# Rebalanced split and whole steps, deeper h buffers and a reordered load, turn and relu schedule in the fused interaction layers and tower

A Trainium2 kernel in raw Bass, reviewed for correctness before it was run.

## The reference

~~~python
import numpy as np
import jax
import jax.numpy as jnp
def _softmax(x, axis=-1):
    return jax.nn.softmax(x, axis=axis)
def _gelu(x):
    return jax.nn.gelu(x, approximate=True)
def _silu(x):
    return jax.nn.silu(x)
def _sigmoid(x):
    return jax.nn.sigmoid(x)
def _layernorm(x, axis=-1, eps=1e-05):
    m = jnp.mean(x, axis=axis, keepdims=True)
    v = jnp.var(x, axis=axis, keepdims=True)
    return (x - m) / jnp.sqrt(v + eps)
def _scatter_add(tgt, idx, src, axis=0):
    return tgt.at[idx].add(src)
def _segment_sum(src, seg, n):
    return jax.ops.segment_sum(src, seg, n)
kernel_name = 'mk_dlrm_tower_d1_rec_r8_6dd591'
def setup_inputs(seed: int=0):
    np.random.seed(seed)
    _w = jnp.asarray
    def _rec_inputs():
        import jax
        import jax.numpy as jnp
        _tk = jax.random.key(seed)
        dense_ctx = jax.random.normal(jax.random.fold_in(_tk, 190), (2048, 16), jnp.float32)
        ids = jnp.stack([jax.random.randint(jax.random.fold_in(_tk, 200 + f), (2048,), 0, v, jnp.int32) for f, v in enumerate([1000, 1000, 1250, 125000, 1250, 1000, 1250, 1000, 12500, 1000, 1000, 1250, 12500, 1250, 1000, 12500, 125000, 125000, 12500, 12500, 125000, 125000, 1000, 12500, 12500, 125000, 125000, 12500, 125000, 1250, 12500, 12500, 1000, 1000, 125000, 12500, 125000, 1250, 125000])], axis=1)
        tbl_0 = 0.05 * jax.random.normal(jax.random.fold_in(_tk, 500 + 0), (1000, 16), jnp.float32)
        tbl_1 = 0.05 * jax.random.normal(jax.random.fold_in(_tk, 500 + 1), (1000, 16), jnp.float32)
        tbl_2 = 0.05 * jax.random.normal(jax.random.fold_in(_tk, 500 + 2), (1250, 16), jnp.float32)
        tbl_3 = 0.05 * jax.random.normal(jax.random.fold_in(_tk, 500 + 3), (125000, 16), jnp.float32)
        tbl_4 = 0.05 * jax.random.normal(jax.random.fold_in(_tk, 500 + 4), (1250, 16), jnp.float32)
        tbl_5 = 0.05 * jax.random.normal(jax.random.fold_in(_tk, 500 + 5), (1000, 16), jnp.float32)
        tbl_6 = 0.05 * jax.random.normal(jax.random.fold_in(_tk, 500 + 6), (1250, 16), jnp.float32)
        tbl_7 = 0.05 * jax.random.normal(jax.random.fold_in(_tk, 500 + 7), (1000, 16), jnp.float32)
        tbl_8 = 0.05 * jax.random.normal(jax.random.fold_in(_tk, 500 + 8), (12500, 16), jnp.float32)
        tbl_9 = 0.05 * jax.random.normal(jax.random.fold_in(_tk, 500 + 9), (1000, 16), jnp.float32)
        tbl_10 = 0.05 * jax.random.normal(jax.random.fold_in(_tk, 500 + 10), (1000, 16), jnp.float32)
        tbl_11 = 0.05 * jax.random.normal(jax.random.fold_in(_tk, 500 + 11), (1250, 16), jnp.float32)
        tbl_12 = 0.05 * jax.random.normal(jax.random.fold_in(_tk, 500 + 12), (12500, 16), jnp.float32)
        tbl_13 = 0.05 * jax.random.normal(jax.random.fold_in(_tk, 500 + 13), (1250, 16), jnp.float32)
        tbl_14 = 0.05 * jax.random.normal(jax.random.fold_in(_tk, 500 + 14), (1000, 16), jnp.float32)
        tbl_15 = 0.05 * jax.random.normal(jax.random.fold_in(_tk, 500 + 15), (12500, 16), jnp.float32)
        tbl_16 = 0.05 * jax.random.normal(jax.random.fold_in(_tk, 500 + 16), (125000, 16), jnp.float32)
        tbl_17 = 0.05 * jax.random.normal(jax.random.fold_in(_tk, 500 + 17), (125000, 16), jnp.float32)
        tbl_18 = 0.05 * jax.random.normal(jax.random.fold_in(_tk, 500 + 18), (12500, 16), jnp.float32)
        tbl_19 = 0.05 * jax.random.normal(jax.random.fold_in(_tk, 500 + 19), (12500, 16), jnp.float32)
        tbl_20 = 0.05 * jax.random.normal(jax.random.fold_in(_tk, 500 + 20), (125000, 16), jnp.float32)
        tbl_21 = 0.05 * jax.random.normal(jax.random.fold_in(_tk, 500 + 21), (125000, 16), jnp.float32)
        tbl_22 = 0.05 * jax.random.normal(jax.random.fold_in(_tk, 500 + 22), (1000, 16), jnp.float32)
        tbl_23 = 0.05 * jax.random.normal(jax.random.fold_in(_tk, 500 + 23), (12500, 16), jnp.float32)
        tbl_24 = 0.05 * jax.random.normal(jax.random.fold_in(_tk, 500 + 24), (12500, 16), jnp.float32)
        tbl_25 = 0.05 * jax.random.normal(jax.random.fold_in(_tk, 500 + 25), (125000, 16), jnp.float32)
        tbl_26 = 0.05 * jax.random.normal(jax.random.fold_in(_tk, 500 + 26), (125000, 16), jnp.float32)
        tbl_27 = 0.05 * jax.random.normal(jax.random.fold_in(_tk, 500 + 27), (12500, 16), jnp.float32)
        tbl_28 = 0.05 * jax.random.normal(jax.random.fold_in(_tk, 500 + 28), (125000, 16), jnp.float32)
        tbl_29 = 0.05 * jax.random.normal(jax.random.fold_in(_tk, 500 + 29), (1250, 16), jnp.float32)
        tbl_30 = 0.05 * jax.random.normal(jax.random.fold_in(_tk, 500 + 30), (12500, 16), jnp.float32)
        tbl_31 = 0.05 * jax.random.normal(jax.random.fold_in(_tk, 500 + 31), (12500, 16), jnp.float32)
        tbl_32 = 0.05 * jax.random.normal(jax.random.fold_in(_tk, 500 + 32), (1000, 16), jnp.float32)
        tbl_33 = 0.05 * jax.random.normal(jax.random.fold_in(_tk, 500 + 33), (1000, 16), jnp.float32)
        tbl_34 = 0.05 * jax.random.normal(jax.random.fold_in(_tk, 500 + 34), (125000, 16), jnp.float32)
        tbl_35 = 0.05 * jax.random.normal(jax.random.fold_in(_tk, 500 + 35), (12500, 16), jnp.float32)
        tbl_36 = 0.05 * jax.random.normal(jax.random.fold_in(_tk, 500 + 36), (125000, 16), jnp.float32)
        tbl_37 = 0.05 * jax.random.normal(jax.random.fold_in(_tk, 500 + 37), (1250, 16), jnp.float32)
        tbl_38 = 0.05 * jax.random.normal(jax.random.fold_in(_tk, 500 + 38), (125000, 16), jnp.float32)
        _rk = jax.random.fold_in(_tk, 7)
        W_top1 = 0.0693375 * jax.random.normal(jax.random.fold_in(_tk, 801), (208, 512), jnp.float32)
        W_top2 = 0.0441942 * jax.random.normal(jax.random.fold_in(_tk, 802), (512, 256), jnp.float32)
        W_top3 = 0.0625 * jax.random.normal(jax.random.fold_in(_tk, 803), (256, 1), jnp.float32)
        b_top1 = jnp.zeros((512,), jnp.float32)
        b_top2 = jnp.zeros((256,), jnp.float32)
        return (dense_ctx, ids, tbl_0, tbl_1, tbl_2, tbl_3, tbl_4, tbl_5, tbl_6, tbl_7, tbl_8, tbl_9, tbl_10, tbl_11, tbl_12, tbl_13, tbl_14, tbl_15, tbl_16, tbl_17, tbl_18, tbl_19, tbl_20, tbl_21, tbl_22, tbl_23, tbl_24, tbl_25, tbl_26, tbl_27, tbl_28, tbl_29, tbl_30, tbl_31, tbl_32, tbl_33, tbl_34, tbl_35, tbl_36, tbl_37, tbl_38, W_top1, b_top1, W_top2, b_top2, W_top3)
    dense_ctx, ids, tbl_0, tbl_1, tbl_2, tbl_3, tbl_4, tbl_5, tbl_6, tbl_7, tbl_8, tbl_9, tbl_10, tbl_11, tbl_12, tbl_13, tbl_14, tbl_15, tbl_16, tbl_17, tbl_18, tbl_19, tbl_20, tbl_21, tbl_22, tbl_23, tbl_24, tbl_25, tbl_26, tbl_27, tbl_28, tbl_29, tbl_30, tbl_31, tbl_32, tbl_33, tbl_34, tbl_35, tbl_36, tbl_37, tbl_38, W_top1, b_top1, W_top2, b_top2, W_top3 = _rec_inputs()
    def _L0_rec_setup():
        import jax, jax.numpy as jnp
        import numpy as np
        key = jax.random.key(seed)
        k1, k2, k3 = jax.random.split(key, 3)
        B, F0, D = (1024, 39, 16)
        L = 128
        hash_x = jax.random.normal(k1, (B, F0, D), dtype=jnp.float32)
        W0 = jax.random.normal(k2, (F0 * F0, L), dtype=jnp.float32) * 0.05
        W1 = jax.random.normal(k3, (F0 * (L // 2), L), dtype=jnp.float32) * 0.05
        return {'hash_x': hash_x, 'W0': W0, 'W1': W1}
    _L0_rec_all = _L0_rec_setup()
    _L0_rec_in = {k: v for k, v in _L0_rec_all.items() if k in ('W0', 'W1')}
    del _L0_rec_all
    return {'dense_ctx': dense_ctx, 'ids': ids, 'tbl_0': tbl_0, 'tbl_1': tbl_1, 'tbl_2': tbl_2, 'tbl_3': tbl_3, 'tbl_4': tbl_4, 'tbl_5': tbl_5, 'tbl_6': tbl_6, 'tbl_7': tbl_7, 'tbl_8': tbl_8, 'tbl_9': tbl_9, 'tbl_10': tbl_10, 'tbl_11': tbl_11, 'tbl_12': tbl_12, 'tbl_13': tbl_13, 'tbl_14': tbl_14, 'tbl_15': tbl_15, 'tbl_16': tbl_16, 'tbl_17': tbl_17, 'tbl_18': tbl_18, 'tbl_19': tbl_19, 'tbl_20': tbl_20, 'tbl_21': tbl_21, 'tbl_22': tbl_22, 'tbl_23': tbl_23, 'tbl_24': tbl_24, 'tbl_25': tbl_25, 'tbl_26': tbl_26, 'tbl_27': tbl_27, 'tbl_28': tbl_28, 'tbl_29': tbl_29, 'tbl_30': tbl_30, 'tbl_31': tbl_31, 'tbl_32': tbl_32, 'tbl_33': tbl_33, 'tbl_34': tbl_34, 'tbl_35': tbl_35, 'tbl_36': tbl_36, 'tbl_37': tbl_37, 'tbl_38': tbl_38, 'W_top1': W_top1, 'b_top1': b_top1, 'W_top2': W_top2, 'b_top2': b_top2, 'W_top3': W_top3, 'L0_rec_W0': _L0_rec_in['W0'], 'L0_rec_W1': _L0_rec_in['W1']}
def reference(dense_ctx, ids, tbl_0, tbl_1, tbl_2, tbl_3, tbl_4, tbl_5, tbl_6, tbl_7, tbl_8, tbl_9, tbl_10, tbl_11, tbl_12, tbl_13, tbl_14, tbl_15, tbl_16, tbl_17, tbl_18, tbl_19, tbl_20, tbl_21, tbl_22, tbl_23, tbl_24, tbl_25, tbl_26, tbl_27, tbl_28, tbl_29, tbl_30, tbl_31, tbl_32, tbl_33, tbl_34, tbl_35, tbl_36, tbl_37, tbl_38, W_top1, b_top1, W_top2, b_top2, W_top3, L0_rec_W0, L0_rec_W1):
    import jax
    import jax.numpy as jnp
    def _L0_rec_ref(hash_x, W0, W1):
        import jax, jax.numpy as jnp
        import numpy as np
        x0 = hash_x
        B, F0, D = x0.shape
        L = W0.shape[1]
        z0 = jnp.einsum('bid,bjd->bdij', x0, x0).reshape(B, D, F0 * F0)
        cur0 = jax.nn.relu(jnp.einsum('bdk,kl->bld', z0, W0))
        next_h, direct0 = jnp.split(cur0, 2, axis=1)
        Fk = next_h.shape[1]
        z1 = jnp.einsum('bid,bjd->bdij', x0, next_h).reshape(B, D, F0 * Fk)
        cur1 = jax.nn.relu(jnp.einsum('bdk,kl->bld', z1, W1))
        result = jnp.concatenate([direct0, cur1], axis=1)
        return jnp.sum(result, axis=-1)
    e = jnp.stack([tbl_0[ids[:, 0]], tbl_1[ids[:, 1]], tbl_2[ids[:, 2]], tbl_3[ids[:, 3]], tbl_4[ids[:, 4]], tbl_5[ids[:, 5]], tbl_6[ids[:, 6]], tbl_7[ids[:, 7]], tbl_8[ids[:, 8]], tbl_9[ids[:, 9]], tbl_10[ids[:, 10]], tbl_11[ids[:, 11]], tbl_12[ids[:, 12]], tbl_13[ids[:, 13]], tbl_14[ids[:, 14]], tbl_15[ids[:, 15]], tbl_16[ids[:, 16]], tbl_17[ids[:, 17]], tbl_18[ids[:, 18]], tbl_19[ids[:, 19]], tbl_20[ids[:, 20]], tbl_21[ids[:, 21]], tbl_22[ids[:, 22]], tbl_23[ids[:, 23]], tbl_24[ids[:, 24]], tbl_25[ids[:, 25]], tbl_26[ids[:, 26]], tbl_27[ids[:, 27]], tbl_28[ids[:, 28]], tbl_29[ids[:, 29]], tbl_30[ids[:, 30]], tbl_31[ids[:, 31]], tbl_32[ids[:, 32]], tbl_33[ids[:, 33]], tbl_34[ids[:, 34]], tbl_35[ids[:, 35]], tbl_36[ids[:, 36]], tbl_37[ids[:, 37]], tbl_38[ids[:, 38]]], axis=1)
    z = _L0_rec_ref(e, L0_rec_W0, L0_rec_W1)
    z = z.reshape(z.shape[0], -1)
    h = jnp.concatenate([z, dense_ctx], axis=1)
    h = jnp.maximum(h @ W_top1 + b_top1, 0.0)
    h = jnp.maximum(h @ W_top2 + b_top2, 0.0)
    y = h @ W_top3
    return y
_drawn_inputs = setup_inputs
def setup_inputs(seed=0):
    import zlib
    import numpy as np
    out = dict(_drawn_inputs(seed))
    spreads = {'b_top1': (0.0, 0.8), 'b_top2': (0.0, 0.439)}
    factors = {'tbl_0': 8.0,
     'tbl_1': 8.0,
     'tbl_2': 8.0,
     'tbl_3': 8.0,
     'tbl_4': 8.0,
     'tbl_5': 8.0,
     'tbl_6': 8.0,
     'tbl_7': 8.0,
     'tbl_8': 8.0,
     'tbl_9': 8.0,
     'tbl_10': 8.0,
     'tbl_11': 8.0,
     'tbl_12': 8.0,
     'tbl_13': 8.0,
     'tbl_14': 8.0,
     'tbl_15': 8.0,
     'tbl_16': 8.0,
     'tbl_17': 8.0,
     'tbl_18': 8.0,
     'tbl_19': 8.0,
     'tbl_20': 8.0,
     'tbl_21': 8.0,
     'tbl_22': 8.0,
     'tbl_23': 8.0,
     'tbl_24': 8.0,
     'tbl_25': 8.0,
     'tbl_26': 8.0,
     'tbl_27': 8.0,
     'tbl_28': 8.0,
     'tbl_29': 8.0,
     'tbl_30': 8.0,
     'tbl_31': 8.0,
     'tbl_32': 8.0,
     'tbl_33': 8.0,
     'tbl_34': 8.0,
     'tbl_35': 8.0,
     'tbl_36': 8.0,
     'tbl_37': 8.0,
     'tbl_38': 8.0,
     'L0_rec_W1': 8.0}
    for name, (base, spread) in spreads.items():
        noise = np.random.default_rng([zlib.crc32(name.encode()), seed]).standard_normal(out[name].shape)
        drawn = base * np.exp(spread * noise) if base else spread * noise
        out[name] = jnp.asarray(drawn.astype(out[name].dtype))
    for name, factor in factors.items():
        out[name] = (out[name] * factor).astype(out[name].dtype)
    return out
~~~

## The kernel before

This version passed the check below.

~~~python
import concourse.bass as bass
from concourse import mybir
from contextlib import ExitStack
P = 128
B = 2048
F = 39
D = 16
L = 128
H = L // 2
TILES = B // P
HALVES = 2
UNITS = TILES * HALVES
DH = D // HALVES
C = DH * P
BANK = 512
SH = 3
ROWS0 = SH * F
PRODUCTS0 = ((0, 0), (1, 0), (0, 1), (1, 1), (0, 2), (1, 2), (0, 3))
STEPS0 = len(PRODUCTS0)
TURNED = 20
RING = SH * TURNED + ROWS0
Q, V = 8, 5
G, U = 16, 4
STEPS1 = U * V
STEPS = STEPS0 + STEPS1
SPLIT0 = (0,)
SPLIT1 = (2, 4, 5, 7, 9, 11, 13, 16, 18)
WHOLE0 = tuple(s for s in range(STEPS0) if s not in SPLIT0)
WHOLE1 = tuple(s for s in range(STEPS1) if s not in SPLIT1)
AFTER = (0, 1, 3, 4, 6, 7, 9)
NZ = 4
NS = 2
NR = 4
NX = 4
NH = 6
M1, M2 = 512, 256
K1, K2 = M1 // P, M2 // P
CH = B // BANK
DENSE = 16
FP = mybir.dt.float32
FR = mybir.dt.float32r
U32 = mybir.dt.uint32
ALU = mybir.AluOpType
ACT = mybir.ActivationFunctionType
def turn_before(u):
    return 14 if u < 3 else 8
def at0(u, s):
    return s if u == 0 else STEPS0 + STEPS * (u - 1) + AFTER[s] + 1 + s
def at1(u, s):
    return STEPS0 + STEPS * u + s + (sum(a < s for a in AFTER) if u < UNITS - 1 else 0)
WHOLE_AT = sorted([at0(u, s) for u in range(UNITS) for s in WHOLE0] + [at1(u, s) for u in range(UNITS) for s in WHOLE1])
SPLIT_AT = sorted([at0(u, s) for u in range(UNITS) for s in SPLIT0] + [at1(u, s) for u in range(UNITS) for s in SPLIT1])
WHOLE_NO = {place: n for n, place in enumerate(WHOLE_AT)}
SPLIT_NO = {place: n for n, place in enumerate(SPLIT_AT)}
def tower(nc, ids, tables, ident_in, dense_t, w0_a, w0_b, w1_whole, w1_split, top, top_small, y):
    ctx = ExitStack()
    with ctx:
        def sb(name, shape, dt=FP):
            return ctx.enter_context(nc.sbuf_tensor(name, shape, dt))
        def sem(name):
            return ctx.enter_context(nc.semaphore(name))
        x_rows = nc.dram_tensor("x_rows", [UNITS, RING, C], FP, kind="Internal").ap()
        h_rows = nc.dram_tensor("h_rows", [UNITS, H, C], FP, kind="Internal").ap()
        ident = sb("ident", [P, P])
        ids_all = sb("ids_all", [P, TILES, F], U32)
        emb = [sb(f"emb{n}", [P, (F + SH - 1) * D]) for n in range(2)]
        emb_spread = [sb(f"emb_spread{n}", [P, DH, ROWS0]) for n in range(2)]
        base_a = sb("base_a", [P, 2 * C])
        base_b = sb("base_b", [P, 2 * C])
        x_ring = sb("x_ring", [P, 2 * C])
        x_more = sb("x_more", [P, NR * C])
        x_lay = [sb(f"x_lay{n}", [P, C]) for n in range(NX)]
        h_lay = [sb(f"h_lay{n}", [P, C]) for n in range(NH)]
        z = [sb(f"z{n}", [P, C]) for n in range(NZ)]
        z_split = [sb(f"z_split{n}", [P, C]) for n in range(NS)]
        z_hi = [sb(f"z_hi{n}", [P, C], FR) for n in range(NS)]
        z_lo = [sb(f"z_lo{n}", [P, C], FR) for n in range(NS)]
        r0 = sb("r0", [P, 2 * C])
        r1 = sb("r1", [P, 2 * C])
        w0 = sb("w0", [ROWS0, STEPS0, L])
        w0_hi = sb("w0_hi", [ROWS0, len(SPLIT0), L], FR)
        w0_lo = sb("w0_lo", [ROWS0, len(SPLIT0), L], FR)
        w1 = sb("w1", [P, len(WHOLE1), L])
        w1_hi = sb("w1_hi", [P, len(SPLIT1), L], FR)
        w1_lo = sb("w1_lo", [P, len(SPLIT1), L], FR)
        small = sb("small", [P, K1 + K2 + K2])
        feat_d = sb("feat_d", [P, B])
        feat_c = sb("feat_c", [P, B])
        def half(t, u):
            return t[:, (u % 2) * C:(u % 2 + 1) * C]
        def more(u, t):
            n = (3 * u + t - 1) % NR
            return x_more[:, n * C:(n + 1) * C]
        w0_raw_a = r0[0:ROWS0, 0:STEPS0 * L].rearrange("p (s l) -> p s l", s=STEPS0)
        w0_raw_b = r0[0:ROWS0, C:C + STEPS0 * L].rearrange("p (s l) -> p s l", s=STEPS0)
        w1_raw = r1[:, 0:len(SPLIT1) * L].rearrange("p (s l) -> p s l", s=len(SPLIT1))
        wt1c = base_a[:, 0:M1]
        wt1d = base_a[:, M1:2 * M1]
        wt2 = base_a[:, 2 * M1:2 * M1 + K1 * M2].rearrange("p (k n) -> p k n", k=K1)
        hid1 = [base_b[:, :].rearrange("p (k c) -> p k c", k=K1), x_ring[:, :].rearrange("p (k c) -> p k c", k=K1)]
        hid2 = [x_more[:, n * C:(n + 1) * C].rearrange("p (k c) -> p k c", k=K2) for n in range(2)]
        y_row = x_more[0:1, 2 * C:4 * C]
        b1 = small[:, 0:K1]
        b2 = small[:, K1:K1 + K2]
        wt3 = small[:, K1 + K2:K1 + 2 * K2]
        psA = ctx.enter_context(nc.psum_tensor("psA", [P, 2 * C], FP))
        psB = ctx.enter_context(nc.psum_tensor("psB", [P, 2 * C], FP))
        ids_loaded = sem("ids_loaded")
        ident_loaded = sem("ident_loaded")
        dense_loaded = sem("dense_loaded")
        w0_loaded = sem("w0_loaded")
        w0_made = sem("w0_made")
        w0_hi_made = sem("w0_hi_made")
        w0_lo_made = sem("w0_lo_made")
        w1_loaded = sem("w1_loaded")
        w1_raw_loaded = sem("w1_raw_loaded")
        w1_hi_made = sem("w1_hi_made")
        w1_lo_made = sem("w1_lo_made")
        small_loaded = sem("small_loaded")
        top_loaded = sem("top_loaded")
        gathered = [sem(f"gathered{n}") for n in range(2)]
        wrapped = sem("wrapped")
        spread = sem("spread")
        x_turned = sem("x_turned")
        x_kept = sem("x_kept")
        x_stored = [sem(f"x_stored{n}") for n in range(2)]
        base_a_loaded = [sem(f"base_a_loaded{n}") for n in range(2)]
        base_b_loaded = [sem(f"base_b_loaded{n}") for n in range(2)]
        more_loaded = [sem(f"more_loaded{n}") for n in range(NR)]
        lay_loaded = [sem(f"lay_loaded{n}") for n in range(NX)]
        hlay_loaded = [sem(f"hlay_loaded{n}") for n in range(NH)]
        z_made = sem("z_made")
        z_used = sem("z_used")
        z_hi_made = sem("z_hi_made")
        z_lo_made = sem("z_lo_made")
        relu0_done = sem("relu0_done")
        relu1_done = sem("relu1_done")
        h_stored = [sem(f"h_stored{n}") for n in range(2)]
        sum_step = sem("sum_step")
        sum0_done = sem("sum0_done")
        sum1_done = sem("sum1_done")
        top1_done = sem("top1_done")
        top1_kept = sem("top1_kept")
        top2_done = sem("top2_done")
        top2_kept = sem("top2_kept")
        top3_done = sem("top3_done")
        y_kept = sem("y_kept")
        y_stored = sem("y_stored")
        block = ctx.enter_context(nc.Block())
        @block.sync
        def _(sp):
            def load_bases(u):
                sp.wait_ge(x_stored[u % 2], 32 * (u // 2) + 32)
                if u >= 2:
                    sp.wait_ge(z_made, at0(u - 2, STEPS0 - 1) + 1)
                a = x_rows[u, 0:ROWS0:SH, :].unsqueeze(1).to_broadcast([F, SH, C])
                sp.dma_start(half(base_a, u)[0:ROWS0, :], a).then_inc(base_a_loaded[u % 2], 16)
                b = x_rows[u, SH * TURNED:RING:SH, :].unsqueeze(1).to_broadcast([F, SH, C])
                sp.dma_start(half(base_b, u)[0:ROWS0, :], b).then_inc(base_b_loaded[u % 2], 16)
            def load_more(u, t):
                n = 3 * u + t - 1
                if n >= NR:
                    pu, pt = divmod(n - NR, 3)
                    last = max(s for s in range(STEPS0) if PRODUCTS0[s][1] == pt + 1)
                    sp.wait_ge(z_made, at0(pu, last) + 1)
                sp.dma_start(more(u, t), x_rows[u, 3 * SH * t:3 * SH * t + P, :]).then_inc(more_loaded[n % NR], 16)
            def load_lay(u, v):
                n = V * u + v
                if n >= NX:
                    pu, pv = divmod(n - NX, V)
                    sp.wait_ge(z_made, at1(pu, U * pv + U - 1) + 1)
                src = x_rows[u, SH * v:SH * (v + V * (Q - 1)) + 1:SH * V, :].unsqueeze(0).to_broadcast([G, Q, C])
                sp.dma_start(x_lay[n % NX][:, :], src).then_inc(lay_loaded[n % NX], 16)
            def load_hlay(u, k):
                n = U * u + k
                sp.wait_ge(h_stored[u % 2], 16 * (u // 2) + 16)
                if n >= NH:
                    pu, pk = divmod(n - NH, U)
                    sp.wait_ge(z_made, at1(pu, U * (V - 1) + pk) + 1)
                src = h_rows[u, k:k + U * (G - 1) + 1:U, :].unsqueeze(1).to_broadcast([G, Q, C])
                sp.dma_start(h_lay[n % NH][:, :], src).then_inc(hlay_loaded[n % NH], 16)
            def body(u):
                load_lay(u, 3)
                load_lay(u, 4)
                if u + 1 < UNITS:
                    load_lay(u + 1, 0)
                    load_lay(u + 1, 1)
                    load_hlay(u + 1, 0)
                    load_hlay(u + 1, 1)
                if u + 2 < UNITS:
                    load_bases(u + 2)
                    load_more(u + 2, 1)
                if u + 1 < UNITS:
                    load_lay(u + 1, 2)
                    load_hlay(u + 1, 2)
                    load_hlay(u + 1, 3)
                if u + 2 < UNITS:
                    load_more(u + 2, 2)
                    load_more(u + 2, 3)
            sp.dma_start(ids_all[:, :, :], ids.bitcast(U32)).then_inc(ids_loaded, 16)
            sp.dma_start(ident[:, :], ident_in).then_inc(ident_loaded, 16)
            sp.dma_start(w0_raw_a, w0_a).then_inc(w0_loaded, 16)
            sp.dma_start(w0_raw_b, w0_b).then_inc(w0_loaded, 16)
            sp.dma_start(w1_raw, w1_split).then_inc(w1_raw_loaded, 16)
            sp.dma_start(w1[:, :, :], w1_whole).then_inc(w1_loaded, 16)
            sp.dma_start(small[:, :], top_small).then_inc(small_loaded, 16)
            sp.dma_start(feat_d[0:H, :], dense_t).then_inc(dense_loaded, 16)
            load_bases(0)
            for t in range(1, 4):
                load_more(0, t)
            load_lay(0, 0)
            load_bases(1)
            load_more(1, 1)
            load_lay(0, 1)
            for k in range(U):
                load_hlay(0, k)
            load_lay(0, 2)
            load_more(1, 2)
            load_more(1, 3)
            for u in range(UNITS):
                body(u)
                if u == UNITS - 2:
                    sp.wait_ge(z_made, at0(UNITS - 1, STEPS0 - 1) + 1)
                    sp.dma_start(base_a[:, :], top).then_inc(top_loaded, 16)
            sp.wait_ge(y_kept, CH)
            sp.dma_start(y.rearrange("b o -> o b"), y_row).then_inc(y_stored, 16)
            sp.wait_ge(y_stored, 16)
        @block.gpsimd
        def _(pool):
            pool.wait_ge(ids_loaded, 16)
            for t in range(TILES):
                if t >= 2:
                    pool.wait_ge(spread, 2 * t - 2)
                for f in range(F):
                    nc.gpsimd.indirect_dma_start(emb[t % 2][:, f * D:(f + 1) * D], None, tables[f],
                                                 bass.IndirectOffsetOnAxis(ids_all[:, t, f:f + 1], 0)).then_inc(gathered[t % 2], 16)
        @block.tensor
        def _(pe):
            def turn_x(u):
                pe.wait_ge(spread, u + 1)
                if u >= 2:
                    pe.wait_ge(relu0_done, u - 1)
                for d in range(DH):
                    last = nc.tensor.transpose(half(psA, u)[0:ROWS0, d * P:(d + 1) * P], emb_spread[u % 2][:, d, :], ident[:, :])
                last.then_inc(x_turned, 1)
            def product(ps, place, k, w, first, last):
                pe.wait_ge(z_made, place + 1)
                for c in range(C // BANK):
                    cs = slice(c * BANK, (c + 1) * BANK)
                    mm = nc.tensor.matmul(ps[:, cs], w, z[WHOLE_NO[place] % NZ][0:k, cs], start=first, stop=last)
                mm.then_inc(z_used, 1)
            def split_product(ps, place, k, w_hi, w_lo, first, last):
                n = SPLIT_NO[place]
                pe.wait_ge(z_hi_made, n + 1)
                for c in range(C // BANK):
                    cs = slice(c * BANK, (c + 1) * BANK)
                    nc.tensor.matmul(ps[:, cs], w_hi, z_hi[n % NS][0:k, cs], start=first, stop=False)
                for c in range(C // BANK):
                    cs = slice(c * BANK, (c + 1) * BANK)
                    nc.tensor.matmul(ps[:, cs], w_lo, z_hi[n % NS][0:k, cs], start=False, stop=False)
                pe.wait_ge(z_lo_made, n + 1)
                for c in range(C // BANK):
                    cs = slice(c * BANK, (c + 1) * BANK)
                    mm = nc.tensor.matmul(ps[:, cs], w_hi, z_lo[n % NS][0:k, cs], start=False, stop=last)
                mm.then_inc(z_used, 1)
            def step0(u, s):
                if s == 0:
                    pe.wait_ge(x_kept, u + 1)
                if s in SPLIT0:
                    n = SPLIT0.index(s)
                    split_product(half(psA, u), at0(u, s), ROWS0, w0_hi[:, n, :], w0_lo[:, n, :], s == 0, s == STEPS0 - 1)
                else:
                    product(half(psA, u), at0(u, s), ROWS0, w0[:, s, :], s == 0, s == STEPS0 - 1)
            def step1(u, s):
                if s == 0 and u >= 2:
                    pe.wait_ge(relu1_done, u - 1)
                if s in SPLIT1:
                    n = SPLIT1.index(s)
                    split_product(half(psB, u), at1(u, s), P, w1_hi[:, n, :], w1_lo[:, n, :], s == 0, s == STEPS1 - 1)
                else:
                    product(half(psB, u), at1(u, s), P, w1[:, WHOLE1.index(s), :], s == 0, s == STEPS1 - 1)
            pe.wait_ge(ident_loaded, 16)
            turn_x(0)
            turn_x(1)
            pe.wait_ge(w0_made, 1)
            pe.wait_ge(w0_lo_made, 1)
            for s in range(STEPS0):
                step0(0, s)
            pe.wait_ge(w1_loaded, 16)
            pe.wait_ge(w1_lo_made, 1)
            for u in range(UNITS):
                for s in range(STEPS1):
                    if s == turn_before(u) and u + 2 < UNITS:
                        turn_x(u + 2)
                    step1(u, s)
                    if s in AFTER and u + 1 < UNITS:
                        step0(u + 1, AFTER.index(s))
            def top1(c):
                cs = slice(c * BANK, (c + 1) * BANK)
                for m in range(K1):
                    if c:
                        pe.wait_ge(top1_kept, (c - 1) * K1 + m + 1)
                    nc.tensor.matmul(psA[:, m * BANK:(m + 1) * BANK], wt1c[:, m * P:(m + 1) * P], feat_c[:, cs],
                                     start=True, stop=False)
                    nc.tensor.matmul(psA[:, m * BANK:(m + 1) * BANK], wt1d[:, m * P:(m + 1) * P], feat_d[:, cs],
                                     start=False, stop=True).then_inc(top1_done, 1)
            pe.wait_ge(top_loaded, 16)
            pe.wait_ge(small_loaded, 16)
            pe.wait_ge(dense_loaded, 16)
            pe.wait_ge(relu1_done, UNITS)
            pe.wait_ge(sum0_done, TILES)
            pe.wait_ge(sum1_done, TILES)
            top1(0)
            for c in range(CH):
                if c + 1 < CH:
                    top1(c + 1)
                for m in range(K2):
                    if c:
                        pe.wait_ge(top2_kept, (c - 1) * K2 + m + 1)
                    for k in range(K1):
                        pe.wait_ge(top1_kept, c * K1 + k + 1)
                        mm = nc.tensor.matmul(psB[:, m * BANK:(m + 1) * BANK], wt2[:, k, m * P:(m + 1) * P],
                                              hid1[c % 2][:, k, :], start=(k == 0), stop=(k == K1 - 1))
                    mm.then_inc(top2_done, 1)
                if c:
                    pe.wait_ge(y_kept, c)
                for k in range(K2):
                    pe.wait_ge(top2_kept, c * K2 + k + 1)
                    mm = nc.tensor.matmul(psB[0:1, K2 * BANK:(K2 + 1) * BANK], wt3[:, k:k + 1], hid2[c % 2][:, k, :],
                                          start=(k == 0), stop=(k == K2 - 1))
                mm.then_inc(top3_done, 1)
        @block.scalar
        def _(act):
            def wrap(t):
                act.wait_ge(gathered[t % 2], 16 * F * (t // 2) + 16 * F)
                nc.scalar.activation(emb[t % 2][:, F * D:], emb[t % 2][:, 0:(SH - 1) * D], ACT.Copy).then_inc(wrapped, 1)
            def spread_x(u):
                act.wait_ge(wrapped, u // 2 + 1)
                if u >= 2:
                    act.wait_ge(x_turned, u - 1)
                e = emb[u // 2 % 2][:, :]
                src = bass.AP(e.tensor, e.offset + DH * (u % 2), [list(e.ap[0]), [1, DH], [D, F], [D, SH]])
                dst = emb_spread[u % 2][:, :, :].rearrange("p d (f b) -> p d f b", f=F)
                nc.scalar.activation(dst, src, ACT.Copy).then_inc(spread, 1)
            def keep_x(u):
                act.wait_ge(x_turned, u + 1)
                if u >= 2:
                    act.wait_ge(x_stored[u % 2], 32 * (u // 2))
                    act.wait_ge(z_made, at0(u - 2, 1) + 1)
                nc.scalar.activation(half(x_ring, u)[0:ROWS0, :], half(psA, u)[0:ROWS0, :], ACT.Copy).then_inc(x_kept, 1)
                act.wait_ge(x_kept, u + 1)
                act.dma_start(x_rows[u, 0:ROWS0, :], half(x_ring, u)[0:ROWS0, :]).then_inc(x_stored[u % 2], 16)
                act.dma_start(x_rows[u, ROWS0:RING, :], half(x_ring, u)[0:RING - ROWS0, :]).then_inc(x_stored[u % 2], 16)
            def relu0(u):
                act.wait_ge(z_used, at0(u, STEPS0 - 1) + 1)
                if u >= 2:
                    act.wait_ge(h_stored[u % 2], 16 * (u // 2))
                    act.wait_ge(sum0_done, u // 2)
                nc.scalar.activation(half(r0, u), half(psA, u), ACT.Relu).then_inc(relu0_done, 1)
                act.wait_ge(relu0_done, u + 1)
                act.dma_start(h_rows[u, :, :], half(r0, u)[0:H, :]).then_inc(h_stored[u % 2], 16)
            def relu1(u):
                act.wait_ge(z_used, at1(u, STEPS1 - 1) + 1)
                if u >= 2:
                    act.wait_ge(sum1_done, u // 2)
                nc.scalar.activation(half(r1, u), half(psB, u), ACT.Relu).then_inc(relu1_done, 1)
            def high(place, k):
                n = SPLIT_NO[place]
                act.wait_ge(z_made, place + 1)
                if n >= NS:
                    act.wait_ge(z_used, SPLIT_AT[n - NS] + 1)
                nc.scalar.activation(z_hi[n % NS][0:k, :], z_split[n % NS][0:k, :], ACT.Copy).then_inc(z_hi_made, 1)
            def body(u):
                for s in range(STEPS1):
                    if s == 2 and u >= 1:
                        relu1(u - 1)
                    if s == turn_before(u) - 1 and u + 2 < UNITS:
                        if u % 2 == 0:
                            wrap(u // 2 + 1)
                        spread_x(u + 2)
                    if s == AFTER[-1] + 2 and u + 1 < UNITS:
                        relu0(u + 1)
                    if s == turn_before(u) + 2 and u + 2 < UNITS:
                        keep_x(u + 2)
                    if s in SPLIT1:
                        high(at1(u, s), P)
                    if s in AFTER and AFTER.index(s) in SPLIT0 and u + 1 < UNITS:
                        high(at0(u + 1, AFTER.index(s)), ROWS0)
            wrap(0)
            spread_x(0)
            spread_x(1)
            keep_x(0)
            act.wait_ge(w0_made, 1)
            nc.scalar.activation(w0_hi[:, :, :], w0[:, SPLIT0[0]:SPLIT0[-1] + 1, :], ACT.Copy).then_inc(w0_hi_made, 1)
            act.wait_ge(w1_raw_loaded, 16)
            nc.scalar.activation(w1_hi[:, :, :], w1_raw, ACT.Copy).then_inc(w1_hi_made, 1)
            keep_x(1)
            for s in SPLIT0:
                high(at0(0, s), ROWS0)
            relu0(0)
            for u in range(UNITS):
                body(u)
            act.wait_ge(w1_lo_made, 1)
            relu1(UNITS - 1)
            def top1_keep(c):
                for m in range(K1):
                    act.wait_ge(top1_done, c * K1 + m + 1)
                    if c >= 2:
                        act.wait_ge(top2_done, (c - 1) * K2)
                    nc.scalar.activation(hid1[c % 2][:, m, :], psA[:, m * BANK:(m + 1) * BANK], ACT.Relu,
                                         bias=b1[:, m:m + 1]).then_inc(top1_kept, 1)
            act.wait_ge(small_loaded, 16)
            top1_keep(0)
            for c in range(CH):
                if c + 1 < CH:
                    top1_keep(c + 1)
                for m in range(K2):
                    act.wait_ge(top2_done, c * K2 + m + 1)
                    if c >= 2:
                        act.wait_ge(top3_done, c - 1)
                    nc.scalar.activation(hid2[c % 2][:, m, :], psB[:, m * BANK:(m + 1) * BANK], ACT.Relu,
                                         bias=b2[:, m:m + 1]).then_inc(top2_kept, 1)
                act.wait_ge(top3_done, c + 1)
                nc.scalar.activation(y_row[:, c * BANK:(c + 1) * BANK], psB[0:1, K2 * BANK:(K2 + 1) * BANK],
                                     ACT.Copy).then_inc(y_kept, 1)
        @block.vector
        def _(dve):
            def make(place, k, a, b):
                if place in SPLIT_NO:
                    n = SPLIT_NO[place]
                    if n >= NS:
                        dve.wait_ge(z_lo_made, n - NS + 1)
                    out = z_split[n % NS]
                else:
                    n = WHOLE_NO[place]
                    if n >= NZ:
                        dve.wait_ge(z_used, WHOLE_AT[n - NZ] + 1)
                    out = z[n % NZ]
                nc.vector.tensor_tensor(out[0:k, :], a[0:k, :], b[0:k, :], ALU.mult).then_inc(z_made, 1)
            def low(place, k):
                n = SPLIT_NO[place]
                dve.wait_ge(z_hi_made, n + 1)
                if n >= NS:
                    dve.wait_ge(z_used, SPLIT_AT[n - NS] + 1)
                nc.vector.tensor_tensor(z_lo[n % NS][0:k, :], z_split[n % NS][0:k, :], z_hi[n % NS][0:k, :].bitcast(FP),
                                        ALU.subtract).then_inc(z_lo_made, 1)
            def step0(u, s):
                c, t = PRODUCTS0[s]
                if s == 0:
                    dve.wait_ge(x_kept, u + 1)
                    dve.wait_ge(base_a_loaded[u % 2], 16 * (u // 2) + 16)
                if s == 1:
                    dve.wait_ge(base_b_loaded[u % 2], 16 * (u // 2) + 16)
                if t:
                    n = 3 * u + t - 1
                    dve.wait_ge(more_loaded[n % NR], 16 * (n // NR) + 16)
                make(at0(u, s), ROWS0, half((base_a, base_b)[c], u), more(u, t) if t else half(x_ring, u))
            def step1(u, s):
                v, k = divmod(s, U)
                nx = V * u + v
                nh = U * u + k
                if k == 0:
                    dve.wait_ge(lay_loaded[nx % NX], 16 * (nx // NX) + 16)
                if v == 0:
                    dve.wait_ge(hlay_loaded[nh % NH], 16 * (nh // NH) + 16)
                make(at1(u, s), P, h_lay[nh % NH], x_lay[nx % NX])
            def low_before(place):
                if place - 1 in SPLIT_NO:
                    k = ROWS0 if place - 1 in ROWS0_AT else P
                    low(place - 1, k)
            ROWS0_AT = {at0(u, s) for u in range(UNITS) for s in SPLIT0}
            def sum_over_d(r, rows, n, out, done):
                width = C
                for step in range(3):
                    nc.vector.tensor_tensor(r[rows, 0:width], r[rows, 0:width], r[rows, width:2 * width],
                                            ALU.add).then_inc(sum_step, 1)
                    dve.wait_ge(sum_step, 3 * n + step + 1)
                    width //= 2
                nc.vector.tensor_tensor(out, r[rows, 0:width], r[rows, width:2 * width], ALU.add).then_inc(done, 1)
            def sum0(t):
                dve.wait_ge(relu0_done, 2 * t + 2)
                sum_over_d(r0, slice(H, P), 2 * t, feat_d[H:P, t * P:(t + 1) * P], sum0_done)
            def sum1(t):
                dve.wait_ge(relu1_done, 2 * t + 2)
                sum_over_d(r1, slice(0, P), 2 * t + 1, feat_c[:, t * P:(t + 1) * P], sum1_done)
            def body(u):
                for s in range(STEPS1):
                    step1(u, s)
                    low_before(at1(u, s))
                    if s in AFTER and u + 1 < UNITS:
                        step0(u + 1, AFTER.index(s))
                        low_before(at0(u + 1, AFTER.index(s)))
                    if s == 5 and u % 2 == 0 and u >= 2:
                        sum1(u // 2 - 1)
                    if s == 2 and u % 2 == 1:
                        sum0(u // 2)
            dve.wait_ge(w0_loaded, 32)
            nc.vector.tensor_tensor(w0[:, :, :], w0_raw_a, w0_raw_b, ALU.add).then_inc(w0_made, 1)
            dve.wait_ge(w0_hi_made, 1)
            nc.vector.tensor_tensor(w0_lo[:, :, :], w0[:, SPLIT0[0]:SPLIT0[-1] + 1, :], w0_hi[:, :, :].bitcast(FP),
                                    ALU.subtract).then_inc(w0_lo_made, 1)
            dve.wait_ge(w1_hi_made, 1)
            nc.vector.tensor_tensor(w1_lo[:, :, :], w1_raw, w1_hi[:, :, :].bitcast(FP),
                                    ALU.subtract).then_inc(w1_lo_made, 1)
            for s in range(STEPS0):
                step0(0, s)
                low_before(at0(0, s))
            for u in range(UNITS):
                body(u)
            sum1(TILES - 1)
def kernel(**inputs):
    import numpy as np
    import concourse.bacc as bacc
    from concourse.bass_utils import run_bass_kernel_spmd
    nc = bacc.Bacc("TRN2", target_bir_lowering=False, num_devices=1)
    arrays = {}
    def given(name, value=None):
        a = np.ascontiguousarray(inputs[name] if value is None else value)
        arrays[f"in_{name}"] = a
        return nc.dram_tensor(f"in_{name}", a.shape, mybir.dt.from_np(a.dtype), kind="ExternalInput").ap()
    ids = np.asarray(inputs["ids"]).reshape(TILES, P, F).transpose(1, 0, 2)
    dense = np.zeros((H, B), np.float32)
    dense[0:DENSE] = np.asarray(inputs["dense_ctx"]).T
    W0 = np.asarray(inputs["L0_rec_W0"])
    w0_a = np.zeros((ROWS0, STEPS0, L), np.float32)
    w0_b = np.zeros((ROWS0, STEPS0, L), np.float32)
    for s, (c, t) in enumerate(PRODUCTS0):
        for p in range(ROWS0):
            i, b = divmod(p, SH)
            one, two = (i + TURNED * c) % F, (i + b + SH * t) % F
            if (c, t, b) != (1, 0, 0):
                w0_a[p, s] = W0[one * F + two]
                if one != two:
                    w0_b[p, s] = W0[two * F + one]
    W1 = np.asarray(inputs["L0_rec_W1"])
    w1 = np.zeros((P, STEPS1, L), np.float32)
    for s in range(STEPS1):
        v, k = divmod(s, U)
        for p in range(P):
            g, q = divmod(p, Q)
            if V * q + v < F:
                w1[p, s] = W1[(V * q + v) * H + U * g + k]
    W_top1 = np.asarray(inputs["W_top1"])
    top = np.zeros((P, 2 * C), np.float32)
    top[:, 0:M1] = W_top1[H:H + L]
    top[0:DENSE, M1:2 * M1] = W_top1[H + L:]
    top[H:P, M1:2 * M1] = W_top1[0:H]
    top[:, 2 * M1:] = np.asarray(inputs["W_top2"]).reshape(K1, P, M2).transpose(1, 0, 2).reshape(P, K1 * M2)
    small = np.concatenate([np.asarray(inputs["b_top1"]).reshape(K1, P).T, np.asarray(inputs["b_top2"]).reshape(K2, P).T,
                            np.asarray(inputs["W_top3"]).reshape(K2, P).T], axis=1)
    y = nc.dram_tensor("out_y", (B, 1), FP, kind="ExternalOutput").ap()
    tower(nc, given("ids", ids), [given(f"tbl_{f}") for f in range(F)], given("ident", np.eye(P, dtype=np.float32)),
          given("dense", dense), given("w0_a", w0_a), given("w0_b", w0_b), given("w1_whole", w1[:, WHOLE1, :]),
          given("w1_split", w1[:, SPLIT1, :]), given("top", top), given("top_small", small), y)
    r = run_bass_kernel_spmd(nc, [arrays], core_ids=[0])
    return r.results[0]["out_y"]
~~~

## The change

The version changes which product steps run as float32r hi/lo pairs: three of the seven layer-0 steps and seven of the twenty layer-1 steps. It interleaves the next unit's layer-0 steps with the first seven layer-1 steps of the current unit. `NH` grows to 8 so that a whole next unit of h layouts can be loaded ahead. Turns, spreads, relus, loads and the second tile's gathers are moved so that each engine finds its operands ready.

~~~diff
--- before.py
+++ after.py
@@ -22,18 +22,18 @@
 Q, V = 8, 5
 G, U = 16, 4
 STEPS1 = U * V
 STEPS = STEPS0 + STEPS1
-SPLIT0 = (0,)
-SPLIT1 = (2, 4, 5, 7, 9, 11, 13, 16, 18)
+SPLIT0 = (0, 3, 6)
+SPLIT1 = (1, 3, 6, 10, 11, 16, 17)
 WHOLE0 = tuple(s for s in range(STEPS0) if s not in SPLIT0)
 WHOLE1 = tuple(s for s in range(STEPS1) if s not in SPLIT1)
-AFTER = (0, 1, 3, 4, 6, 7, 9)
+AFTER = (0, 1, 2, 3, 4, 5, 6)
 NZ = 4
 NS = 2
 NR = 4
 NX = 4
-NH = 6
+NH = 8
 M1, M2 = 512, 256
 K1, K2 = M1 // P, M2 // P
 CH = B // BANK
 DENSE = 16
@@ -42,9 +42,9 @@
 U32 = mybir.dt.uint32
 ALU = mybir.AluOpType
 ACT = mybir.ActivationFunctionType
 def turn_before(u):
-    return 14 if u < 3 else 8
+    return 14 if u == 0 else 2
 def at0(u, s):
     return s if u == 0 else STEPS0 + STEPS * (u - 1) + AFTER[s] + 1 + s
 def at1(u, s):
     return STEPS0 + STEPS * u + s + (sum(a < s for a in AFTER) if u < UNITS - 1 else 0)
@@ -181,23 +181,27 @@
                 sp.dma_start(h_lay[n % NH][:, :], src).then_inc(hlay_loaded[n % NH], 16)
             def body(u):
                 load_lay(u, 3)
                 load_lay(u, 4)
-                if u + 1 < UNITS:
-                    load_lay(u + 1, 0)
-                    load_lay(u + 1, 1)
-                    load_hlay(u + 1, 0)
-                    load_hlay(u + 1, 1)
-                if u + 2 < UNITS:
+                if 0 < u < UNITS - 2:
                     load_bases(u + 2)
                     load_more(u + 2, 1)
                 if u + 1 < UNITS:
+                    load_lay(u + 1, 0)
+                if 0 < u < UNITS - 2:
+                    load_more(u + 2, 2)
+                if u + 1 < UNITS:
+                    load_lay(u + 1, 1)
+                if 0 < u < UNITS - 2:
+                    load_more(u + 2, 3)
+                if u + 1 < UNITS:
+                    for k in range(U):
+                        load_hlay(u + 1, k)
                     load_lay(u + 1, 2)
-                    load_hlay(u + 1, 2)
-                    load_hlay(u + 1, 3)
-                if u + 2 < UNITS:
-                    load_more(u + 2, 2)
-                    load_more(u + 2, 3)
+                if u == 0:
+                    load_bases(2)
+                    for t in range(1, 4):
+                        load_more(2, t)
             sp.dma_start(ids_all[:, :, :], ids.bitcast(U32)).then_inc(ids_loaded, 16)
             sp.dma_start(ident[:, :], ident_in).then_inc(ident_loaded, 16)
             sp.dma_start(w0_raw_a, w0_a).then_inc(w0_loaded, 16)
             sp.dma_start(w0_raw_b, w0_b).then_inc(w0_loaded, 16)
@@ -209,15 +213,14 @@
             for t in range(1, 4):
                 load_more(0, t)
             load_lay(0, 0)
             load_bases(1)
-            load_more(1, 1)
-            load_lay(0, 1)
+            for t in range(1, 4):
+                load_more(1, t)
             for k in range(U):
                 load_hlay(0, k)
+            load_lay(0, 1)
             load_lay(0, 2)
-            load_more(1, 2)
-            load_more(1, 3)
             for u in range(UNITS):
                 body(u)
                 if u == UNITS - 2:
                     sp.wait_ge(z_made, at0(UNITS - 1, STEPS0 - 1) + 1)
@@ -228,8 +231,10 @@
         @block.gpsimd
         def _(pool):
             pool.wait_ge(ids_loaded, 16)
             for t in range(TILES):
+                if t == 1:
+                    pool.wait_ge(relu0_done, 1)
                 if t >= 2:
                     pool.wait_ge(spread, 2 * t - 2)
                 for f in range(F):
                     nc.gpsimd.indirect_dma_start(emb[t % 2][:, f * D:(f + 1) * D], None, tables[f],
@@ -371,30 +376,30 @@
                     act.wait_ge(z_used, SPLIT_AT[n - NS] + 1)
                 nc.scalar.activation(z_hi[n % NS][0:k, :], z_split[n % NS][0:k, :], ACT.Copy).then_inc(z_hi_made, 1)
             def body(u):
                 for s in range(STEPS1):
-                    if s == 2 and u >= 1:
-                        relu1(u - 1)
-                    if s == turn_before(u) - 1 and u + 2 < UNITS:
+                    if s == turn_before(u) - 2 and u + 2 < UNITS:
                         if u % 2 == 0:
                             wrap(u // 2 + 1)
                         spread_x(u + 2)
-                    if s == AFTER[-1] + 2 and u + 1 < UNITS:
-                        relu0(u + 1)
-                    if s == turn_before(u) + 2 and u + 2 < UNITS:
+                    if s == turn_before(u) + 4 and u + 2 < UNITS:
                         keep_x(u + 2)
                     if s in SPLIT1:
                         high(at1(u, s), P)
                     if s in AFTER and AFTER.index(s) in SPLIT0 and u + 1 < UNITS:
                         high(at0(u + 1, AFTER.index(s)), ROWS0)
+                    if s == 1 and u >= 1:
+                        relu1(u - 1)
+                    if s == 11 and u + 1 < UNITS:
+                        relu0(u + 1)
+            act.wait_ge(w0_made, 1)
+            nc.scalar.activation(w0_hi[:, :, :], w0[:, 0:STEPS0:3, :], ACT.Copy).then_inc(w0_hi_made, 1)
+            act.wait_ge(w1_raw_loaded, 16)
+            nc.scalar.activation(w1_hi[:, :, :], w1_raw, ACT.Copy).then_inc(w1_hi_made, 1)
             wrap(0)
             spread_x(0)
             spread_x(1)
             keep_x(0)
-            act.wait_ge(w0_made, 1)
-            nc.scalar.activation(w0_hi[:, :, :], w0[:, SPLIT0[0]:SPLIT0[-1] + 1, :], ACT.Copy).then_inc(w0_hi_made, 1)
-            act.wait_ge(w1_raw_loaded, 16)
-            nc.scalar.activation(w1_hi[:, :, :], w1_raw, ACT.Copy).then_inc(w1_hi_made, 1)
             keep_x(1)
             for s in SPLIT0:
                 high(at0(0, s), ROWS0)
             relu0(0)
@@ -489,16 +494,16 @@
                     low_before(at1(u, s))
                     if s in AFTER and u + 1 < UNITS:
                         step0(u + 1, AFTER.index(s))
                         low_before(at0(u + 1, AFTER.index(s)))
-                    if s == 5 and u % 2 == 0 and u >= 2:
+                    if s == 8 and u % 2 == 0 and u >= 2:
                         sum1(u // 2 - 1)
-                    if s == 2 and u % 2 == 1:
+                    if s == 8 and u % 2 == 1:
                         sum0(u // 2)
             dve.wait_ge(w0_loaded, 32)
             nc.vector.tensor_tensor(w0[:, :, :], w0_raw_a, w0_raw_b, ALU.add).then_inc(w0_made, 1)
             dve.wait_ge(w0_hi_made, 1)
-            nc.vector.tensor_tensor(w0_lo[:, :, :], w0[:, SPLIT0[0]:SPLIT0[-1] + 1, :], w0_hi[:, :, :].bitcast(FP),
+            nc.vector.tensor_tensor(w0_lo[:, :, :], w0[:, 0:STEPS0:3, :], w0_hi[:, :, :].bitcast(FP),
                                     ALU.subtract).then_inc(w0_lo_made, 1)
             dve.wait_ge(w1_hi_made, 1)
             nc.vector.tensor_tensor(w1_lo[:, :, :], w1_raw, w1_hi[:, :, :].bitcast(FP),
                                     ALU.subtract).then_inc(w1_lo_made, 1)
~~~

## The check

The check is the build for the chip, then a run in the instruction-level simulator with its race detector on. The run must end, and the outputs must be finite and agree with the reference within bounds. The ways it can end:

A. it passes
B. a data race: two accesses to the same memory (SBUF, PSUM or DRAM) that nothing orders, a PSUM bank conflict among them
C. a semaphore race: a wait that different increments can meet, or an increment or clear that is not ordered with a wait and can change what the wait sees
D. deadlock or hang: instructions wait on each other for ever, whether the build finds the cycle, the simulator stops, or the run times out
E. NaN or inf turns up in an output or on the way
F. wrong values: finite, but they differ from the reference by more than the check allows
G. a read of memory that was never written or still holds another tile's data, or an access out of bounds
H. the build refuses the kernel: no space, an operand or instruction that the hardware rules do not allow, or a check of the builder such as low-precision accumulation
I. the chip stops the program with an error

## The review, before the run

**Space and shapes.** `h_lay` grows by 8 KiB per partition. The SBUF tensors add up to about 200,100 bytes per partition, below the roughly 208 KiB that the Trainium skill's SBUF page leaves usable. `w0[:, 0:STEPS0:3, :]` picks steps 0, 3 and 6, which matches `SPLIT0` and the three columns of `w0_hi` and `w0_lo`. `w1_raw` takes 7*128 = 896 columns of `r1` and fits.

**Place numbering.** With `AFTER = (0..6)`, at1(u,s) = 7+27u+s+min(s,7) for u < 31, and at0(u+1,i) = 7+27u+2i+1. The DVE and PE loops visit places in that order, so `z_made` and `z_used` counts agree with the places.

**Prologue buffers.**
- `load_more(1,2)` reuses slot 0 after `z_made >= 4`, past the last t=1 product (s=3).
- `load_more(1,3)` reuses slot 1 after `z_made >= 6`, past the last t=2 product (s=5).
- `w0_raw` in `r0` is read before `w0_made`, which ACT waits on before it writes `r0`.
- Moving the `w0_hi` and `w1_hi` copies ahead of `wrap(0)` adds no cycle. Their inputs come only from loads and from the first DVE add.

**Steady-state loads.** `load_bases(2)` and the `load_more(2,t)` calls now close SP's body(0), after `keep_x(2)` becomes possible at s=18. DVE first needs them in body(1). For u >= 1, spread at s=0, turn at s=2 and keep at s=6 are in a workable order. `load_hlay(u+1,k)` follows `relu0(u+1)` at s=11, and `NH = 8` leaves two full units of slots. The pool's new wait on `relu0_done` holds tile 1 and the tiles behind it, not tile 0; tile 1 is first needed by `wrap(1)` in body(0).

**Split buffers, the place of least trust.** `low` is deferred by one place. `low_before(place)` runs after the make of `place` and performs `low(place - 1, k)`. Before the change only step 0 of layer 0 was split, so its low part followed the make of step 1, inside the prologue loop. Now step 6, the last layer-0 step, is split too.

The DVE prologue with numbers:
- make(0), make(1), low(0), make(2), make(3), make(4), low(3), make(5), make(6).
- After make(6), `low_before(6)` looks at place 5, which is whole, so nothing is done. The loop ends with `z_lo_made` = 2.
- low(6) can come only from `low_before(at1(0, 0))`, with at1(0,0) = 7. That call sits after `step1(0, 0)` in body(0).

`step1(0,0)` has v = 0 and first runs `dve.wait_ge(hlay_loaded[nh % NH], ...)`, that is `hlay_loaded[0] >= 16`. The chain behind that wait is:
- SP's `load_hlay(0, 0)` is the first increment of `hlay_loaded[0]`, and it waits for `h_stored[0] >= 16`.
- `h_stored[0]` comes from ACT's `relu0(0)`, which waits `z_used >= at0(0, 6) + 1 = 7`.
- The seventh `z_used` is PE's `split_product` for place 6. SPLIT_NO[6] = 2, so it stops at `pe.wait_ge(z_lo_made, n + 1)`, which needs 3.
- The third `z_lo_made` is low(6), which DVE issues only after the wait on `hlay_loaded[0]`.

The cycle DVE → SP → ACT → PE → DVE is closed, and no other instruction increments any of these semaphores in time. Within later bodies the same deferral is harmless: place at0(u+1,6) is followed by step1(u,7), whose h layouts belong to unit u and are already loaded. Only the prologue, where the next make depends on the h of the same unit, locks up. A flush of low(6) after the prologue loop, or keeping step 6 whole, would break the cycle.

**Races before that point.** The accesses reached are ordered by `x_kept`, `x_stored`, `more_loaded`, `z_made`, `z_hi_made` and `z_lo_made` as before. For make(6), z_split slot 0 is guarded by `z_lo_made >= 1`. For high(6), z_hi slot 0 is guarded by `z_used >= 1`. Numerics are never reached.

Chances: A 2%, B 1%, C 1%, D 94%, E 0%, F 1%, G 0%, H 1%, I 0%.

Forecast: D

## The result

The version deadlocked.

~~~text
DeadlockException: Deadlock detected!
simulate(): machine quiescent with 10 timeline(s) still parked — deadlock:
  core 0 I-1193: parked on SemWait { wait: SyncWait { sync_type: semaphore, id: 145, ant_name: Some("relu0_done"), wait_mode: sem_ge_imm, wait_value: Some(1), wait_reg: None }, receive_overhead_ns: 8 }
  core 0 I-3019: parked on DeviceAcquire { device: Engine { engine: PE, component: WAIT_STAGE }, role: OTHER, parts: DeviceParts { mask: 65535, mode: 0 } }
  core 0 I-3019: parked on SemWait { wait: SyncWait { sync_type: semaphore, id: 144, ant_name: Some("z_lo_made"), wait_mode: sem_ge_imm, wait_value: Some(3), wait_reg: None }, receive_overhead_ns: 29 }
  core 0 I-3020: parked on DeviceAcquire { device: Engine { engine: PE, component: WAIT_STAGE }, role: OTHER, parts: DeviceParts { mask: 65535, mode: 0 } }
  core 0 I-3023: parked on DeviceAcquire { device: Engine { engine: PE, component: WAIT_STAGE }, role: OTHER, parts: DeviceParts { mask: 65535, mode: 0 } }
  core 0 I-76: parked on SemWait { wait: SyncWait { sync_type: semaphore, id: 147, ant_name: Some("h_stored0"), wait_mode: sem_ge_imm, wait_value: Some(16), wait_reg: None }, receive_overhead_ns: 0 }
  core 0 I-7709: parked on SemWait { wait: SyncWait { sync_type: semaphore, id: 142, ant_name: Some("z_used"), wait_mode: sem_ge_imm, wait_value: Some(7), wait_reg: None }, receive_overhead_ns: 8 }
  core 0 I-7711: parked on DeviceAcquire { device: Engine { engine: Activation, component: WAIT_STAGE }, role: OTHER, parts: DeviceParts { mask: 65535, mode: 0 } }
  core 0 I-9371: parked on SemWait { wait: SyncWait { sync_type: semaphore, id: 133, ant_name: Some("hlay_loaded0"), wait_mode: sem_ge_imm, wait_value: Some(16), wait_reg: None }, receive_overhead_ns: 11 }
  Core 0: PE waits for DVE, DVE waits for SP, SP waits for ACT, ACT waits for PE.
  Core 0: PE is stuck at I-3019 (Matmult, kernel.py:269): z_lo_made (Sem144) is 2 and must be >= 3. DVE I-9375 (TensorTensor, kernel.py:450) would add 1, but comes 3 instructions after I-9371, where DVE is stuck; 317 more instructions would add to it.
  Core 0: DVE is stuck at I-9371 (EventSemaphore, just before kernel.py:444): hlay_loaded0 (Sem133) is 0 and must be >= 16. SP I-76 (DMACopy, kernel.py:181) would add 16, but SP is stuck at it; 15 more instructions would add to it.
  Core 0: SP is stuck at I-76 (DMACopy, kernel.py:181): h_stored0 (Sem147) is 0 and must be >= 16. ACT I-7711 (DMACopy, kernel.py:366) would add 16, but comes 1 instruction after I-7709, where ACT is stuck; 15 more instructions would add to it.
[cut]
~~~

## The repair

A later version passed the same check. Against the failing version:

~~~diff
--- before.py
+++ after.py
@@ -470,7 +470,7 @@
                     dve.wait_ge(hlay_loaded[nh % NH], 16 * (nh // NH) + 16)
                 make(at1(u, s), P, h_lay[nh % NH], x_lay[nx % NX])
             def low_before(place):
-                if place - 1 in SPLIT_NO:
+                if place - 1 in SPLIT_NO and place != STEPS0:
                     k = ROWS0 if place - 1 in ROWS0_AT else P
                     low(place - 1, k)
             ROWS0_AT = {at0(u, s) for u in range(UNITS) for s in SPLIT0}
@@ -510,6 +510,7 @@
             for s in range(STEPS0):
                 step0(0, s)
                 low_before(at0(0, s))
+            low(at0(0, STEPS0 - 1), ROWS0)
             for u in range(UNITS):
                 body(u)
             sum1(TILES - 1)
~~~

## Which parts matter

Each of these was run through the same check:

- only the part of the repair at lines 473 to 473 (from `if place - 1 in SPLIT_NO:`) of the failing version: deadlocked, as before
- only the part of the repair at lines 513 to 513 (from `for u in range(UNITS):`) of the failing version: failed with a data race ("RaceCondition: Single-core race (core 0) / WRITE(z_split0) without proper synchronization with prior op READ(z_split0) which is DVE instruction #15, but this WRITE is only synchronized with DVE instructions through #13. / Prior Instruction I-9378 : DVE TensorTensor wait:S[z_used]>=1 out=[dt.float32r@z_lo0_set:[[1024, 117], [1, 1024]]] in=[dt.float32@z_split0_set:[[1024, 117], [1, 1024]], dt.float32@z_hi0_set:[[1024, 117], [1, 1024]]] op=AluOpType.subtract  update:S[z_lo_made]++1")

## Why

**The fault.** `SPLIT0 = (0, 3, 6)` makes the last layer-0 step a split step. The DVE code produces a split step's low part one place late: `low_before` tests `if place - 1 in SPLIT_NO:` after the make of `place`.

In the prologue loop `for s in range(STEPS0)`, the DVE order is make(0), make(1), low(0), make(2), make(3), make(4), low(3), make(5), make(6). The call `low_before(6)` looks at place 5, which is whole. The loop therefore ends with `z_lo_made` at 2, and low(6) is left to `low_before(7)` in body(0). That call stands after `step1(0, 0)`.

**Waiter and holder in code order.**

- DVE: `step1(0, 0)`, after its wait on `lay_loaded`, executes `dve.wait_ge(hlay_loaded[nh % NH], 16 * (nh // NH) + 16)`. low(6), the third `z_lo_made`, comes after it.
- SP: `load_hlay(0, 0)` waits for `h_stored0` at 16. Its own DMA would then raise `hlay_loaded0`.
- ACT: `relu0(0)` waits for `z_used` at 7. The h store that raises `h_stored0` follows that wait.
- PE: place 6 is split number 2, so `split_product` waits for `z_lo_made` at 3. Its last matmul, which gives the seventh `z_used`, follows that wait.

So DVE waits for SP, SP for ACT, ACT for PE, and PE for DVE. The tool prints this cycle with the same values: `z_lo_made (Sem144) is 2 and must be >= 3`, `hlay_loaded0 (Sem133) is 0 and must be >= 16`, `h_stored0` at 16 and `z_used` at 7. The further increments it counts all belong to engines that are themselves stuck.

In the version before, `SPLIT0 = (0,)`. Place 6 was whole, and low(0) ran inside the prologue, so the late low part never met the h wait.

**The repair.** `low(at0(0, STEPS0 - 1), ROWS0)` after the prologue loop issues low(6) before the h wait. It needs only `z_hi_made` at 3 and `z_used` at 1, and both come from work that does not depend on h. The guard `place != STEPS0` drops the old deferred copy at place 7, which is exactly at1(0,0).

Both lines are needed. With the guard alone, low(6) is not issued anywhere, and the run deadlocked as before. With the added call alone, low(6) is issued twice and the run failed with a data race on `z_split0`.

The race can be counted out. Numbering the DVE `tensor_tensor` instructions from one (three for weights), the first low(6) is 13, make(7) is 14 and the second low(6) is 15. Place 9 is split number 4 and writes `z_split` slot 0 after waiting for `z_lo_made` at 3. Instruction 13 already satisfies that wait, so no semaphore wait orders the write after the read by instruction 15. This agrees with the tool's "#15" and "#13".

The repair is a cure. The low part is computed once, from the same operands, ahead of the wait that depends on it.

**What has no part in it.** `AFTER`, `SPLIT1`, `NH`, `turn_before`, the load order, the pool's wait and the moved relus all stay in the repaired version, which passed. The instruction parked on `relu0_done` at 1 matches the pool's new wait. It is outside the printed cycle and only a consequence of it.

In later units, the place after at0(u+1,6) is at1(u,7), which has v = 1 and no h wait. The deferral does no harm there.

No run reverts `SPLIT0` alone, so that removing step 6 from it, with the `w0[:, 0:STEPS0:3, :]` slices changed to match, would also end the deadlock rests on the code (not run).

## On a chip

The fault would hang a chip too: the four waits are real semaphore waits in the kernel, and each increment they need stands, in its engine's program order, behind another of the four waits. The Trainium skill's "Debugging Trainium Hangs" page lists an unsatisfiable set of semaphore waits as a cause of kernel hangs, reported as a timeout or status 1204. No chip run is shown.

## The review in hindsight

The forecast was right, and its cycle is the one the tool printed. The deciding step was writing out the DVE prologue instruction by instruction and seeing that `low_before(6)` looks at place 5. That left low(6) behind the `hlay_loaded` wait of `step1(0, 0)`. Asking next what that wait depends on closed the chain through SP, ACT and PE.

The proposed fix is incomplete: "A flush of low(6) after the prologue loop, or keeping step 6 whole, would break the cycle." The sentence claims only that the cycle breaks; as a repair, a flush by itself fails. The run with only the added call ended in a data race on `z_split0`, because `low_before(7)` still issued low(6) a second time. The line `low_before(at1(u, s))` in body(0), which the review had named as the place where low(6) comes from, showed that it also had to be suppressed.

## What to carry to other kernels

When a helper emits work for the previous step after the current one, check the last step of each loop: its work moves past the loop's end and behind the next section's first waits. Changing which steps take that path, as a table such as `SPLIT0` does, calls for tracing the seam between prologue and body again, including what the next wait depends on. When deferred work is flushed early, also remove the deferred copy: the first copy's increment already meets the wait that guards the buffer, so that wait does not order the second copy's read before the next write.
